# A change to a kernel

A Trainium2 kernel in raw Bass. Each change is traced through the code before it is run; then its result is given, and at the end why.

## The inputs

From the reference program:

~~~python
kernel_name = 'mk_conv_attn_hybrid_d2_conv_nchw128_r2_171883'
~~~

The reference program's inputs, by name, type and shape:

~~~text
x: float32 [4, 64, 32, 32]
L0_conv_wq: float32 [32, 64]
L0_conv_wk: float32 [32, 64]
L0_conv_wv: float32 [32, 64]
L0_conv_wo: float32 [64, 32]
L1_attn_Wq: float32 [64, 512]
L1_attn_Wk: float32 [64, 512]
L1_attn_Wv: float32 [64, 512]
L1_attn_Wo: float32 [512, 64]
L1_ffn_W: float32 [64, 64]
L1_ffn_V: float32 [64, 64]
L1_ffn_gamma: float32 [64]
L1_ffn_beta: float32 [64]
~~~

## The kernel

This version passes the check below. Parts that the changes do not touch are left out, as marked.

~~~python
import concourse.bass as bass
from concourse import mybir
from contextlib import ExitStack
B, C, N = 4, 64, 1024
MC = 32
H, D = 8, 64
P = 128
NT = N // P
CW = 512
NC = N // CW
TPC = CW // P
HEADS = B * H
PO = C + 1
CONV_ITEMS, ATTN_ITEMS = NT * NC, 9
PAIRS = H // 2
UNITS = B + B * PAIRS
ITEMS = B * CONV_ITEMS + B * H * ATTN_ITEMS
HALVES = B * NC + B * H * NC
ST_RING, MX_RING, P_RING, E_RING, Q_RING = 3, 2, 10, 10, 3
LAG = 6
# ... lines 21 to 27 stand in the diff
NEG = -1e30
ATTN_RUNS = [
    [(0, 0, 4, 0)],
    [(1, 1, 3, 0), (3, 3, 1, 3)],
# ... lines 32 to 41 left out
ATTN_MAXES = [
# ... lines 43 to 68 left out
LN1_PACE = (1, 4)
LN1_APPLY_SLOT = (27, 92, 148, 220)
KEY_SLOTS = ((35, 37), (100, 104), (154, 158), (226, 230))
MATRIX_SLOTS = (0, 2, 16, 18)
# ... lines 73 to 79 stand in the diff
    return i // CONV_ITEMS if i < CONV_ITEMS * B else B + (i - CONV_ITEMS * B) // (2 * ATTN_ITEMS)
def batch_of(v):
    return v if v < B else (v - B) // PAIRS
def runs_of(i):
    n = i - first_slot(unit_of(i))
    return [(n % NT, n // NT * TPC, TPC, 0)] if unit_of(i) < B else ATTN_RUNS[n // 2]
# ... lines 86 to 102 left out
def half_of(v, c, r):
    return v * NC + c if v < B else B * NC + (v - B) * 2 * NC + 2 * c + r
CLOSED_BY = [(v, c, 0, first_slot(v) + NT * (c + 1) - 1) for v in range(B) for c in range(NC)] \
    + [(v, c, r, first_slot(v) + 2 * ATTN_ITEM_OF_HALF[c] + r) for v in range(B, UNITS) for c in range(NC)
# ... lines 107 to 112 left out
PREPS = sorted((g, v, k) for v in range(UNITS) for k, g in enumerate(prep_slots(v)))
AUXES = sorted(
    [(-40, 0, "conv_matrix", 0)]
    + [(g, 0, "max_transpose_half", c) for c, g in enumerate(CONV_MAXT_SLOTS_0)]
    + [(first_slot(v) + (CONV_MAXT_SLOT if v < B else ATTN_MAXT_SLOT), 0, "max_transpose", v)
       for v in range(1, UNITS)]
    + [(first_slot(v) + s, 1, "project", 4 * v + k) for v in range(B)
       for k, s in enumerate({0: PROJECT_SLOTS_0, 1: PROJECT_SLOTS_1}.get(v, PROJECT_SLOTS))]
    + [(first_slot(v) + (CONV_VALUES_SLOT if v else CONV_VALUES_SLOT_0), 1, "conv_values", v) for v in range(B)]
    + [(first_slot(v) + s, 1, "queries", 2 * v + c) for v in range(B, UNITS)
       for c, s in enumerate(QUERY_SLOTS_1 if v == B else QUERY_SLOTS)]
    + [(first_slot(v) + s, 1, "values", 2 * v + c) for v in range(B, UNITS)
       for c, s in enumerate(ATTN_VALUES_SLOTS)]
    + [(g, 2, "matrix", k) for k, g in enumerate(MATRIX_SLOTS)]
# ... lines 127 to 133 stand in the diff
    while m < len(PREPS):
        n = 1 if PREPS[m][1] < B else 2
        if PREPS[m][0] == g:
            found.append(tuple(range(m, m + n)))
        m += n
    return found
def auxes_at(g):
    return [m for m, step in enumerate(AUXES) if step[0] == g]
# ... lines 142 to 147 left out
def rows(r):
    return slice(r * C, (r + 1) * C)
def build(nc, x_cm, x_tm, conv_w, conv_vo, attn_w, ffn, gb, const, out):
    f32, f16, bf16, i32 = mybir.dt.float32, mybir.dt.float16, mybir.dt.bfloat16, mybir.dt.int32
    ALU, ACT, AX = mybir.AluOpType, mybir.ActivationFunctionType, mybir.AxisListType.X
    SCALE = float(D) ** -0.5
    ctx = ExitStack()
    with ctx:
        def sb(name, shape, dt=f32):
            return ctx.enter_context(nc.sbuf_tensor(name, shape, dt))
        def sem(name):
            return ctx.enter_context(nc.semaphore(name))
        xc = sb("x_channels", [P, B * N])
        x16 = sb("x_split", [P, B * N], f16)
        tok = sb("tokens", [P, NT * B * C])
# ... lines 163 to 170 left out
        ffn_w = sb("ffn_weights", [P, 2, P])
        gbt = sb("gamma_beta", [P, 2])
        cst = sb("constants", [P, CONST_COLS])
# ... lines 174 to 195 left out
        scaled = sb("scaled_outputs", [P, NC, TPC, C])
        rden = sb("reciprocal_denominators", [P, NC, TPC])
# ... lines 198 to 200 left out
        mrow0 = [sb(f"first_minus_max_rows{i}", [TPC, P], f16) for i in range(2)]
# ... lines 202 to 208 left out
        mv = sb("ln3_mean_var", [P, NT * B, 2])
        rstd = sb("ln3_rstd", [P, NT * B])
        var_eps = sb("ln3_var_eps", [P, NT * B])
        nwt = sb("ln3_newton_scratch", [P, NT * B])
        xd = sb("ln_centred", [P, NT, C])
# ... lines 214 to 222 stand in the diff
        probs_flat = e32[:].rearrange("p r c -> p (r c)")
# ... lines 224 to 230 stand in the diff
        act_table = sb("function_of_a_constant", [P, 1])
        flag = sb("not_solved", [1, 2], i32)
        zseq = sb("seq_pre_activation", [P, 2])
        diff = x16[:].bitcast(f32)
# ... lines 235 to 246 stand in the diff
        s_tok = sem("tokens_loaded")
        s_w = sem("attn_weights_loaded")
        s_cst = sem("constants_loaded")
        s_ffn = sem("ffn_loaded")
# ... lines 251 to 259 left out
        s_aux_used = sem("aux_used")
# ... lines 261 to 268 left out
        s_scaled = sem("outputs_scaled")
        s_added = sem("outputs_added")
# ... lines 271 to 275 left out
        s_l3 = sem("ln3_ready")
        s_l3t = sem("ln3_third_batch_ready")
        s_tr = sem("ln3_transposes_in_psum")
        s_trc = sem("ln3_transposes_copied")
        s_t2 = sem("token_transposes_in_psum")
        s_t2c = sem("token_transposes_copied")
# ... lines 282 to 290 left out
        s_y = sem("sweep_chunks")
# ... lines 292 to 298 left out
        s_out = sem("out_added")
# ... lines 300 to 304 left out
        def chunk(y, k):
            return y[:, k // 2, 1 + (k % 2) * CW:1 + (k % 2 + 1) * CW]
        def of_heads(t, r):
            return t[:].rearrange("p (g r c) -> p g r c", r=2, g=H // 2)[:, :, r, :]
        def aux_by_pair():
            return AUX[:, 0:H // 2 * C].rearrange("p (g c) -> p g c", c=C)
        def link(ins):
            CHAIN[0] += 1
            ins.then_inc(s_chain, 1)
# ... lines 314 to 319 stand in the diff
        def pe_conv_prep(m):
            _, v, k = PREPS[m]
            if m >= MX_RING:
                nc.tensor.wait_ge(s_prep_used, m - MX_RING + 1)
            o, q = MX[m % MX_RING], q_hi[v % Q_RING]
            if k == 0:
                nc.tensor.wait_ge(s_aux_used, AUX_OF["project", 4 * v + 3] + 1)
# ... lines 327 to 329 left out
        def pe_max_masks(m):
            _, v, k = PREPS[m]
            nc.tensor.wait_ge(s_prep_used, m + 2 - MX_RING)
            for r in range(2):
                opened = False
                for t, j0, tiles, at in ATTN_MAXES[k // 2][0]:
                    if j0 + tiles - 1 == t:
                        end = (at + tiles) * P
                        nc.tensor.matmul(MX[(m + r) % MX_RING][:, end - P:end], identbf[:], masks[:, 1, :],
                                         start=not opened, stop=False, skip_group_check=True)
                        opened = True
        def pe_maxes(m):
            _, v, k = PREPS[m]
            b, q = batch_of(v), q_hi[v % Q_RING]
            if k == 0:
                nc.tensor.wait_ge(s_aux_used, AUX_OF["queries", 2 * v + 1] + 1)
# ... lines 346 to 395 left out
        def pe_values(i):
# ... lines 397 to 399 left out
            if n == 0:
                nc.tensor.wait_ge(s_aux_used, values_ready(v))
# ... lines 402 to 405 left out
            for item, (j, t0, tiles, at) in value_runs(i):
                for k in range(tiles):
                    c, t = (t0 + k) // TPC, (t0 + k) % TPC
                    half = half_of(v, c, r)
                    opens = half not in OPENED
                    if opens:
                        OPENED.add(half)
                        if half >= 2:
                            nc.tensor.wait_ge(s_scaled, half - 1)
                    cols, dst = slice((at + k) * P, (at + k + 1) * P), OT[half % 2][:, t * PO:t * PO + PO]
                    if whole(item):
                        ins = nc.tensor.matmul(dst, e32[:, item % E_RING, cols], v32[v % 2][:, j, r, :],
                                               start=opens, stop=True, skip_group_check=True)
                        continue
                    hi, lo = p_hi[:, item % P_RING, cols], p_lo[:, item % P_RING, cols]
                    nc.tensor.matmul(dst, hi, v_hi[v % 2][:, j, r, :], start=opens, stop=False,
                                     skip_group_check=True)
                    nc.tensor.matmul(dst[:, 0:C], hi, v_lo[v % 2][:, j, r, :], start=False, stop=False,
                                     skip_group_check=True)
# ... lines 425 to 435 stand in the diff
            if m:
                nc.tensor.wait_ge(s_aux_used, m)
            if what == "conv_matrix":
                nc.tensor.wait_ge(s_cvo, 16)
                ins = nc.tensor.matmul(AUX[:, 0:C], cvo[:, 0:P], cvo[:, P:P + C], start=True, stop=True)
            elif what == "max_transpose_half":
                nc.tensor.wait_ge(s_rowmax, k + 1)
                ins = nc.tensor.transpose(AUX[0:TPC, 0:P], m8[0][:, k * TPC:(k + 1) * TPC],
                                          cst[:, K_IDENT:K_IDENT + P])
            elif what == "project":
# ... lines 446 to 448 left out
                cols = slice(j // 2 * P, (j // 2 + 1) * P)
                x = x16[:, v * N + j % 2 * CW:v * N + (j % 2 + 1) * CW]
                ins = pe_split_product(AUX[:], (cw_hi[:, cols], cw_lo[:, cols]), (x, x))
            elif what == "max_transpose":
                nc.tensor.wait_ge(s_rowmax, k + 2)
                tiles = NT if k < B else 2 * NT
                ins = nc.tensor.transpose(AUX[0:tiles, 0:P], m8[k % 2][:, 0:tiles], cst[:, K_IDENT:K_IDENT + P])
            elif what == "conv_values":
                for j in range(NT):
                    x = x16[:, k * N + j * P:k * N + (j + 1) * P]
                    ins = pe_split_product(AUX[:, j * C:(j + 1) * C], (x, x), (wov_hi[:], wov_lo[:]))
            elif what == "queries":
# ... lines 461 to 464 left out
                if v == B and c == 0:
                    nc.tensor.wait_ge(s_aux_used, AUX_OF["matrix", 3] + 1)
                x = xs[:, b * N + c * CW:b * N + (c + 1) * CW]
                ins = pe_split_product(AUX[:], (a_hi[:, g * P:(g + 1) * P], a_lo[:, g * P:(g + 1) * P]), (x, x))
            elif what == "values":
# ... lines 470 to 472 left out
                for t in range(TPC):
                    x = xs[:, b * N + (c * TPC + t) * P:b * N + (c * TPC + t + 1) * P]
                    ins = pe_split_product(AUX[:, t * P:(t + 1) * P], (x, x), w)
            elif what == "matrix":
# ... lines 477 to 480 left out
                for pair in range(H // 2):
                    if k < 2:
                        ins = nc.tensor.matmul(AUX[:, pair * C:(pair + 1) * C], wqT[r:r + C, pair, :],
                                               wkT[r:r + C, pair, 0:C], start=True, stop=True)
                    else:
                        ins = nc.tensor.matmul(AUX[:, pair * C:(pair + 1) * C], wvT[r:r + C, pair, :],
                                               wo[r:r + C, pair, :], start=True, stop=True)
            elif what == "keys":
                if k % 2 == 0:
                    nc.tensor.wait_ge(s_xt, k // 2 + 1)
                for t in range(TPC):
                    ins = nc.tensor.transpose(AUX[:, t * P:(t + 1) * P],
                                              xh[:, k % 2 * TPC + t, :, :].rearrange("p a c -> p (a c)"),
# ... lines 494 to 506 stand in the diff
            pe_aux(0)
            pe.wait_ge(s_cws, 1)
            for g in range(FIRST_SLOT, LAST_SLOT):
# ... lines 510 to 527 left out
                if len(items) == 2:
                    pe_score_masks(g)
                for m in pairs:
                    pe_maxes(m)
# ... lines 532 to 550 stand in the diff
                        pe.wait_ge(s_wx16, k + 1)
                    pe.wait_ge(s_y, 4 * w + k + 1)
                    yp = y16[w % 2][:, k // 2, (k % 2) * CW:(k % 2) * CW + CW]
                    nc.tensor.matmul(V_BANKS[k][:], ident16[:], wx16[:, k * CW:(k + 1) * CW], start=True, stop=False)
                    nc.tensor.matmul(V_BANKS[k][:], v16[:], yp, start=False, stop=True).then_inc(s_v, 1)
            for w in range(FULL_SWEEPS):
                for k in range(4):
                    pe.wait_ge(s_y, 4 * (HALF_SWEEPS + w) + k + 1)
                    yp = y32[w % 2][:, k // 2, (k % 2) * CW:(k % 2) * CW + CW]
                    nc.tensor.matmul(V_BANKS[k][:], ffn_w[:, 1, :], yp, start=True, stop=True).then_inc(s_v, 1)
            pe.wait_ge(s_dm, 1)
            nc.tensor.transpose(FLAG_BANK[0:1, 0:P], dmax[:, 4:5], cst[:, K_IDENT:K_IDENT + P]).then_inc(s_dmt, 1)
            pe.wait_ge(s_flag, 1)
            f = pe.value_load(flag[0:1, 0:1], min_val=0, max_val=1)
            yl = y32[FULL_SWEEPS % 2]
            with pe.If(f > 0):
                with pe.Fori(0, N) as t:
                    pe.wait_ge(s_sy, t + 1)
                    nc.tensor.matmul(SEQ_BANK[:, 0:2], ffn_w[:, 1, :],
                                     yl[:, :, bass.ds(t, 1)].rearrange("p a b -> p (a b)"),
                                     start=True, stop=True).then_inc(s_sv, 1)
        def act_item(i):
# ... lines 573 to 577 left out
            o, scale = ST[i % ST_RING], 1.0 if unit_of(i) < B else SCALE
# ... lines 579 to 584 left out
        def act_aux(m):
# ... lines 586 to 589 left out
            if what == "conv_matrix":
                nc.scalar.activation(wov_hi[:], AUX[:, 0:C], ACT.Copy).then_inc(s_aux_cast, 1)
            elif what == "project":
                v, j = k // 4, k % 4
                if j < 2:
                    nc.scalar.activation(cxs[:, v * N + j * CW:v * N + (j + 1) * CW], AUX[:], ACT.Identity,
                                         bias=cst[:, K_IDENT:K_IDENT + 1]).then_inc(s_aux_cast, 1)
                else:
                    nc.scalar.activation(q_hi[v % Q_RING][:, j % 2 * CW:(j % 2 + 1) * CW], AUX[:],
                                         ACT.Copy).then_inc(s_aux_cast, 1)
            elif what == "conv_values":
                if k >= 2:
                    nc.scalar.wait_ge(s_values, first_slot(k - 1))
                x = AUX[:].rearrange("p (t c) -> p t c", c=C)
                nc.scalar.activation(v32[k % 2][:, :, 0, 0:C], x, ACT.Copy)
                nc.scalar.activation(v_hi[k % 2][:, :, 0, 0:C], x, ACT.Copy).then_inc(s_aux_cast, 1)
            elif what == "values":
                v, c = k // 2, k % 2
                nc.scalar.wait_ge(s_values, first_slot(v - 1))
                x, tiles = AUX[:].rearrange("p (t r c) -> p t r c", r=2, c=C), slice(c * TPC, (c + 1) * TPC)
                nc.scalar.activation(v32[v % 2][:, tiles, :, 0:C], x, ACT.Copy)
                nc.scalar.activation(v_hi[v % 2][:, tiles, :, 0:C], x, ACT.Copy).then_inc(s_aux_cast, 1)
            elif what == "queries":
                nc.scalar.activation(q_hi[k // 2 % Q_RING][:, k % 2 * CW:(k % 2 + 1) * CW], AUX[:],
                                     ACT.Copy).then_inc(s_aux_cast, 1)
            elif what == "matrix":
                nc.scalar.activation(of_heads(a_hi if k < 2 else pr_hi, k % 2), aux_by_pair(),
                                     ACT.Copy).then_inc(s_aux_cast, 1)
            elif what == "keys":
# ... lines 619 to 628 stand in the diff
            act.dma_start(cst[:], const).then_inc(s_cst, 16)
            act.dma_start(aw[:].rearrange("p w g c -> p (w g c)"), attn_w).then_inc(s_w, 16)
            act.wait_ge(s_cst, 16)
            nc.scalar.activation(act_table[:], cst[:, 0:1], ACT.Exp)
            act_aux(0)
            for g in range(FIRST_SLOT, LAST_SLOT):
                for m in auxes_at(g):
                    act_aux(m)
# ... lines 637 to 653 stand in the diff
                    act.wait_ge(s_v, 4 * w + k + 1)
                    if w >= 1:
                        act.wait_ge(s_v, min(4 * w + k + 1, 4 * (w - 1) + k + 2))
                    nc.scalar.activation(dst[:, k // 2, 1 + (k % 2) * CW:1 + (k % 2) * CW + CW],
                                         V_BANKS[k][:], ACT.Sigmoid).then_inc(s_y, 1)
            for w in range(FULL_SWEEPS):
                dst = y32[(w + 1) % 2]
                for k in range(4):
                    act.wait_ge(s_z, 4 * w + k + 1)
                    nc.scalar.activation(dst[:, k // 2, 1 + (k % 2) * CW:1 + (k % 2) * CW + CW],
                                         zsw[:, k, :], ACT.Sigmoid).then_inc(s_y, 1)
            act.wait_ge(s_flag, 1)
            f = act.value_load(flag[0:1, 0:1], min_val=0, max_val=1)
            yl = y32[FULL_SWEEPS % 2]
            with act.If(f > 0):
                with act.Fori(0, N) as t:
                    act.wait_ge(s_sz, t + 1)
                    nc.scalar.activation(yl[:, :, bass.ds(t + 1, 1)].rearrange("p a b -> p (a b)"), zseq[:],
                                         ACT.Sigmoid).then_inc(s_sy, 1)
        def dve_prep(m):
            _, v, k = PREPS[m]
            o = MX[m % MX_RING]
# ... lines 676 to 679 left out
            else:
                _, blocks, at, step = ATTN_MAXES[k // 2]
                n = TPC // blocks
                a = amx[v % 2][:, k % 2, :]
                dst = a[:, at:at + (n - 1) * step + 1:step] if n > 1 else a[:, at:at + 1]
                nc.vector.reduce_max(dst, o[:].rearrange("p (n w) -> p n w", n=n), AX).then_inc(s_prep_used, 1)
# ... lines 686 to 698 left out
        def dve_max_rows(m):
            what, k = AUXES[m][2:]
            if what == "max_transpose_half":
                nc.vector.wait_ge(s_aux, m + 1)
                nc.vector.tensor_scalar(mrow0[k][:], AUX[0:TPC, 0:P], -1.0, None, ALU.mult).then_inc(s_aux_used, 1)
# ... lines 704 to 706 left out
            nc.vector.tensor_scalar(mrow[k % 2][0:tiles, :], AUX[0:tiles, 0:P], -1.0, None,
                                    ALU.mult).then_inc(s_aux_used, 1)
        def dve_aux(m):
# ... lines 710 to 712 left out
            if what == "conv_matrix":
                nc.vector.tensor_tensor(out=wov_lo[:], in0=AUX[:, 0:C], in1=wov_hi[:],
                                        op=ALU.subtract).then_inc(s_aux_used, 1)
            elif what == "project":
                v, j = k // 4, k % 4
                if j < 2:
                    a = cxs[64:96, v * N + j * CW:v * N + (j + 1) * CW]
                    nc.vector.tensor_tensor(out=a, in0=AUX[64:96, :], in1=a, op=ALU.subtract).then_inc(s_aux_used, 1)
                else:
                    a = q_hi[v % Q_RING][96:P, j % 2 * CW:(j % 2 + 1) * CW]
                    nc.vector.tensor_tensor(out=a, in0=AUX[96:P, :], in1=a, op=ALU.subtract).then_inc(s_aux_used, 1)
            elif what == "matrix":
                hi, lo = (of_heads(x, k % 2) for x in ((a_hi, a_lo) if k < 2 else (pr_hi, pr_lo)))
                nc.vector.tensor_tensor(out=lo, in0=aux_by_pair(), in1=hi, op=ALU.subtract).then_inc(s_aux_used, 1)
            elif what == "conv_values":
                nc.vector.tensor_tensor(out=v_lo[k % 2][:, :, 0, :], in0=AUX[:].rearrange("p (t c) -> p t c", c=C),
                                        in1=v_hi[k % 2][:, :, 0, 0:C], op=ALU.subtract).then_inc(s_aux_used, 1)
            elif what == "values":
                v, tiles = k // 2, slice(k % 2 * TPC, (k % 2 + 1) * TPC)
                nc.vector.tensor_tensor(out=v_lo[v % 2][:, tiles, :, :],
                                        in0=AUX[:].rearrange("p (t r c) -> p t r c", r=2, c=C),
                                        in1=v_hi[v % 2][:, tiles, :, 0:C], op=ALU.subtract).then_inc(s_aux_used, 1)
            elif what == "queries":
                v, cols = k // 2, slice(k % 2 * CW, (k % 2 + 1) * CW)
                nc.vector.tensor_tensor(out=q_lo[v % Q_RING][:, cols], in0=AUX[:], in1=q_hi[v % Q_RING][:, cols],
                                        op=ALU.subtract).then_inc(s_aux_used, 1)
            elif what == "keys":
                cols = slice(k * CW, (k + 1) * CW)
                nc.vector.tensor_tensor(out=xs_lo[:, cols], in0=AUX[:], in1=xs_hi[:, cols],
# ... lines 742 to 748 stand in the diff
            po = OT[i][:, 0:TPC * PO].rearrange("p (t c) -> p t c", c=PO)
            nc.vector.reciprocal(rden[:, i, :], po[:, :, C:PO].rearrange("p t c -> p (t c)")).then_inc(s_recip, 1)
            if half >= 2:
                nc.vector.wait_ge(s_added, half - 1)
            nc.vector.wait_ge(s_recip, half + 1)
            nc.vector.tensor_tensor(out=scaled[:, i, :, :], in0=po[:, :, 0:C],
                                    in1=rden[:, i, :].unsqueeze(2).to_broadcast([P, TPC, C]),
                                    op=ALU.mult).then_inc(s_scaled, 1)
        def dve_rsqrt_start(r, v):
            link(nc.vector.tensor_scalar(r.bitcast(i32), v.bitcast(i32), -0.5, 1597463007.0, ALU.mult, ALU.add))
        def dve_newton(r, v, w, ready=None):
            link(nc.vector.tensor_tensor(out=w, in0=r, in1=v, op=ALU.mult))
            link(nc.vector.scalar_tensor_tensor(out=w, in0=w, scalar=-0.5, in1=r, op0=ALU.mult, op1=ALU.mult))
            ins = nc.vector.scalar_tensor_tensor(out=r, in0=w, scalar=1.5, in1=r, op0=ALU.add, op1=ALU.mult)
            if ready is None:
                link(ins)
            else:
                ins.then_inc(ready, 1)
        def dve_ln1(group, step):
            b0, b1 = LN1_GROUPS[group]
            cols = slice(b0 * NT, b1 * NT)
            if step == 0:
                nc.vector.wait_ge(s_added, b1 * NC)
# ... lines 772 to 786 left out
        def dve_ln3_tile(b, t, first):
            if first:
                nc.vector.wait_ge(s_added, (B + (b + 1) * H) * NC)
            link(nc.vector.bn_stats(stats3[:, t, :], tok[:, (t * B + b) * C:(t * B + b + 1) * C]))
            link(nc.vector.bn_aggr(mv[:, t * B + b, :], stats3[:, t, :]))
        def ln3_views(b0, b1, t0, t1):
            return (x[:].rearrange("p (t b) -> p t b", b=B)[:, t0:t1, b0:b1] for x in (var_eps, rstd, nwt))
        def ln3_rstd(step, b0, b1, t0=0, t1=NT, ready=None):
            v, r, w = ln3_views(b0, b1, t0, t1)
            if step == 0:
                link(nc.vector.tensor_scalar_add(v, mv4[:, t0:t1, b0:b1, 1], LN_EPS))
                dve_rsqrt_start(r, v)
            else:
                dve_newton(r, v, w, ready if step == 3 else None)
        def ln3_views_of_half(k, b0, b1):
            tiles = slice(k * TPC, (k + 1) * TPC)
            shape = [P, TPC, b1 - b0, C]
            x, y = (a[:].rearrange("p (t b c) -> p t b c", b=B, c=C)[:, tiles, b0:b1, :] for a in (tok, xh3))
            mean = mv4[:, tiles, b0:b1, 0:1].to_broadcast(shape)
            scale = rstd[:].rearrange("p (t b) -> p t b", b=B)[:, tiles, b0:b1].unsqueeze(3).to_broadcast(shape)
            return x, y, mean, scale
        def dve_norms(g):
            for group in range(len(LN1_GROUPS)):
                step, off = divmod(g - LN1_SLOT[group], LN1_PACE[group])
                if off == 0 and 0 <= step < LN1_STEPS:
                    dve_ln1(group, step)
            for b in range(B - 1):
                t, odd = divmod(g - LN3_SLOT[b], 2)
                if 0 <= t < NT and not odd:
                    dve_ln3_tile(b, t, t == 0)
# ... lines 817 to 835 stand in the diff
            link(nc.vector.tensor_copy(cw_hi[:], cw[:]))
            nc.vector.tensor_tensor(out=cw_lo[:], in0=cw[:], in1=cw_hi[:], op=ALU.subtract).then_inc(s_cws, 1)
            dve.wait_ge(s_x[0], 32)
            link(nc.vector.tensor_copy(x16[:, 0:N], xc[:, 0:N]))
            nc.vector.tensor_tensor(out=x16[C:P, 0:N], in0=xc[C:P, 0:N], in1=x16[C:P, 0:N],
                                    op=ALU.subtract).then_inc(s_x16, 1)
            dve_aux(0)
            dve.wait_ge(s_cst, 16)
            nc.vector.tensor_copy(ident16[:], cst[:, K_IDENT:K_IDENT + P])
            nc.vector.tensor_copy(identbf[:], cst[:, K_IDENT:K_IDENT + P])
            nc.vector.tensor_copy(masks[:].rearrange("p a c -> p (a c)"), cst[:, K_MASK_T:K_MASK_T + 2 * P])
            for i in range(2):
# ... lines 848 to 850 left out
                ins = nc.vector.memset(y16[i][:, :, 0:1], 0.0)
            ins.then_inc(s_init, 1)
            for g in range(FIRST_SLOT, LAST_SLOT):
                for half in HALVES_AT.get(g, ()):
                    dve_scale(half)
                for m in auxes_at(g):
                    if AUXES[m][2] in ("max_transpose", "max_transpose_half"):
# ... lines 858 to 863 left out
                        dve_rowmax_half(c)
                for v in range(1, UNITS):
                    if g == prep_slots(v)[-1]:
                        dve_rowmax(v)
# ... lines 868 to 882 stand in the diff
            avg = BN_BANK
            nc.vector.tensor_copy(bwk[:, 0:1], avg[:, 0:1])
            nc.vector.tensor_tensor(out=bwk[:, 1:2], in0=bmv[:, 0:1], in1=avg[:, 0:1], op=ALU.subtract)
            nc.vector.tensor_scalar_add(bwk[:, 2:3], avg[:, 1:2], 1e-5).then_inc(s_bn3, 1)
            dve.wait_ge(s_bn3, 1)
            link(nc.vector.scalar_tensor_tensor(out=bwk[:, 3:4], in0=bwk[:, 1:2], scalar=bwk[:, 1:2], in1=bwk[:, 2:3],
                                                op0=ALU.mult, op1=ALU.add))
            r, t = bwk[:, 4:5], bwk[:, 7:8]
            nc.vector.tensor_scalar(bwk[:, 2:3], bwk[:, 3:4], -0.5, None, ALU.mult)
            dve_rsqrt_start(r, bwk[:, 3:4])
            for _ in range(3):
                link(nc.vector.scalar_tensor_tensor(out=t, in0=r, scalar=r, in1=bwk[:, 2:3],
                                                    op0=ALU.mult, op1=ALU.mult))
                link(nc.vector.scalar_tensor_tensor(out=r, in0=t, scalar=1.5, in1=r, op0=ALU.add, op1=ALU.mult))
            link(nc.vector.tensor_tensor(out=bwk[:, 5:6], in0=bwk[:, 4:5], in1=gbt[:, 0:1], op=ALU.mult))
            link(nc.vector.tensor_tensor(out=bwk[:, 7:8], in0=bwk[:, 5:6], in1=bwk[:, 0:1], op=ALU.mult))
            nc.vector.tensor_tensor(out=bwk[:, 6:7], in0=gbt[:, 1:2], in1=bwk[:, 7:8],
                                    op=ALU.subtract).then_inc(s_bn5, 1)
# ... lines 901 to 921 stand in the diff
                    dve.wait_ge(s_v, 4 * (HALF_SWEEPS + w) + k + 1)
                    if w:
                        dve.wait_ge(s_y, 4 * (HALF_SWEEPS + w) + k + 1)
# ... lines 925 to 933 stand in the diff
            nc.vector.reduce_max(dmax[:, 4:5], dmax[:, 0:4], AX).then_inc(s_dm, 1)
            dve.wait_ge(s_dmt, 1)
            link(nc.vector.reduce_max(dmax[0:1, 5:6], FLAG_BANK[0:1, 0:P], AX))
# ... lines 937 to 939 left out
            with dve.If(f > 0):
                nc.vector.memset(diff[:, 0:1], 0.0).then_inc(s_sy, 1)
                wx2 = wx[:].rearrange("p (a n) -> p a n", a=2)
                with dve.Fori(0, N) as t:
                    dve.wait_ge(s_sv, t + 1)
                    nc.vector.tensor_tensor(out=zseq[:], in0=SEQ_BANK[:, 0:2],
                                            in1=wx2[:, :, bass.ds(t, 1)].rearrange("p a b -> p (a b)"),
                                            op=ALU.add).then_inc(s_sz, 1)
# ... lines 948 to 955 stand in the diff
            nc.gpsimd.tensor_copy(x16[:, b * N:(b + 1) * N], xc[:, b * N:(b + 1) * N]).then_inc(s_xh, 1)
            nc.gpsimd.wait_ge(s_xh, b)
            nc.gpsimd.tensor_tensor(out=x16[C:P, b * N:(b + 1) * N], in0=xc[C:P, b * N:(b + 1) * N],
                                    in1=x16[C:P, b * N:(b + 1) * N], op=ALU.subtract).then_inc(s_x16, 1)
        def pool_low(i):
            nc.gpsimd.wait_ge(s_probs, i + 1)
            nc.gpsimd.tensor_tensor(out=p_lo[:, i % P_RING, :], in0=e32[:, i % E_RING, :],
                                    in1=p_hi[:, i % P_RING, :], op=ALU.subtract).then_inc(s_rest, 1)
        def pool_add(half):
            v, c, _, _ = CLOSED_BY[half]
            b = batch_of(v)
            nc.gpsimd.wait_ge(s_scaled, half + 1)
            if half:
                nc.gpsimd.wait_ge(s_added, half)
            dst = tok3[:, c * TPC:(c + 1) * TPC, b * C:(b + 1) * C]
            nc.gpsimd.tensor_tensor(out=dst, in0=scaled[:, half % 2, :, :], in1=dst, op=ALU.add).then_inc(s_added, 1)
# ... lines 972 to 976 left out
        def pool_ln1(b):
            tiles = slice(b * NT, (b + 1) * NT)
            nc.gpsimd.wait_ge(s_rstd1, 1 if b == 0 else 2)
            nc.gpsimd.wait_ge(s_added, (b + 1) * NC)
            if b:
                nc.gpsimd.wait_ge(s_aux, AUX_OF["keys", 2 * b - 1] + 1)
            pool_link(nc.gpsimd.tensor_tensor(out=xd[:], in0=tok3[:, :, b * C:(b + 1) * C],
                                              in1=mv1[:, tiles, 0:1].to_broadcast([P, NT, C]), op=ALU.subtract))
            for r in range(2):
                ins = nc.gpsimd.tensor_tensor(out=xh[:, :, r, :], in0=xd[:],
                                              in1=rstd1[:, tiles].unsqueeze(2).to_broadcast([P, NT, C]), op=ALU.mult)
            pool_link(ins)
            nc.gpsimd.memset(xh[:, :, :, 0:1], 1.0).then_inc(s_xt, 1)
        def pool_ln3(k, b0, b1, done):
            x, y, mean, scale = ln3_views_of_half(k, b0, b1)
            pool_link(nc.gpsimd.tensor_tensor(out=y, in0=x, in1=mean, op=ALU.subtract))
            nc.gpsimd.tensor_tensor(out=y, in0=y, in1=scale, op=ALU.mult).then_inc(done, 1)
        @block.gpsimd
        def _(pool):
# ... lines 996 to 998 left out
            for i, t in enumerate((wqT, wkT, wvT)):
                shape = [P, H // 2, 2, C]
                nc.gpsimd.tensor_tensor(out=t[:].rearrange("p g (k c) -> p g k c", k=2),
                                        in0=aw[:, i].unsqueeze(2).to_broadcast(shape),
                                        in1=aw[:, i, :, 0:1].unsqueeze(2).to_broadcast(shape),
                                        op=ALU.subtract).then_inc(s_wt, 1)
            pool_split_x(2)
            pool_split_x(3)
            pool.wait_ge(s_x16, B)
# ... lines 1008 to 1014 stand in the diff
                for b in range(B):
                    if g == LN1_APPLY_SLOT[b]:
                        pool_ln1(b)
                if g == LN3_PAIR_SLOT + 8:
                    pool.wait_ge(s_rstd3, 1)
                    pool.wait_ge(s_added, (B + 2 * H) * NC)
                if g == LN3_THIRD_SLOT + 8:
                    pool.wait_ge(s_rstd3, 2)
                    pool.wait_ge(s_added, (B + 3 * H) * NC)
                for k in range(NC):
                    if g == LN3_PAIR_SLOT + 8 + 4 * k:
                        pool_ln3(k, 0, 2, s_l3)
                    if g == LN3_THIRD_SLOT + 8 + 4 * k:
                        pool_ln3(k, 2, 3, s_l3t)
            ya, yb = y32[(FULL_SWEEPS - 1) % 2], y32[FULL_SWEEPS % 2]
            for k in range(4):
                pool.wait_ge(s_y, 4 * (HALF_SWEEPS + FULL_SWEEPS) + k + 1)
                nc.gpsimd.tensor_tensor(out=diff[:, k * CW:(k + 1) * CW], in0=chunk(ya, k), in1=chunk(yb, k),
                                        op=ALU.subtract).then_inc(s_df, 1)
        @block.sync
        def _(sp):
            sp.dma_start(cw[:], conv_w).then_inc(s_cw, 16)
            sp.dma_start(xc[0:C, 0:N], x_cm[0]).then_inc(s_x[0], 16)
            sp.dma_start(cvo[:], conv_vo).then_inc(s_cvo, 16)
            for b in range(1, B):
                for r in range(2):
                    sp.dma_start(xc[r * C:(r + 1) * C, b * N:(b + 1) * N], x_cm[b]).then_inc(s_x[b], 16)
            sp.dma_start(tok[:], x_tm).then_inc(s_tok, 16)
            sp.dma_start(ffn_w[:], ffn).then_inc(s_ffn, 16)
            sp.dma_start(gbt[:], gb).then_inc(s_ffn, 16)
            for m, (_, _, what, k) in enumerate(AUXES):
                if what == "max_transpose_half":
                    sp.wait_ge(s_aux_used, m + 1)
                    sp.dma_start(q_hi[0][0:1, k * CW:(k + 1) * CW], mrow0[k][:]).then_inc(s_maxrow, 16)
                elif what == "max_transpose":
                    sp.wait_ge(s_aux_used, m + 1)
# ... lines 1051 to 1053 left out
                elif what == "keys" and k % 2:
                    sp.wait_ge(s_aux_used, m + 1)
                    cols = slice(k // 2 * N, (k // 2 + 1) * N)
                    sp.dma_start(xs[0:C, cols], xs_hi[0:C, cols]).then_inc(s_xs, 16)
                    sp.dma_start(xs[C:P, cols], xs_lo[C:P, cols]).then_inc(s_xs, 16)
            def store(k):
                sp.dma_start(out[(k // 2) * P:(k // 2 + 1) * P, (k % 2) * CW:(k % 2 + 1) * CW],
                             outt[:, k * CW:(k + 1) * CW]).then_inc(s_store, 16)
            for k in range(4):
                sp.wait_ge(s_out, k + 1)
# ... lines 1064 to 1067 left out
            with sp.If(f > 0):
                for k in range(4):
                    sp.wait_ge(s_out, 4 + k + 1)
# ... lines 1071 to 1122 left out
~~~

## The check

Each version is built for the chip and then run in the instruction-level simulator with its race detector on. The run must end, and the outputs must be finite and agree with the reference within bounds. A version can fail by a data race, a semaphore race, a deadlock, NaN or inf, wrong values, a read of memory that it has not written, or a refusal by the build. The simulator fills memory that was never written with NaN and refuses most reads of bytes that still belong to an earlier tile.

## Change 1, to the kernel above

~~~diff
--- before.py
+++ after.py
@@ -21,7 +21,7 @@
 CONV_WHOLE, ATTN_WHOLE = 4, 6
 LN_EPS = 1e-5
 HALF_SWEEPS = 5
-FULL_SWEEPS = 6
+FULL_SWEEPS = 5
 RESIDUAL_LIMIT = 2.0 ** -19
 K_IDENT, K_AVG, K_MASK_T, K_MASK_R = 0, 128, 256, 384
 CONST_COLS = 512
@@ -73,7 +73,8 @@
 LN3_SLOT = (143, 215, 287)
 LN3_PAIR_SLOT = 233
 LN3_THIRD_SLOT = 305
-LN3_TRANSPOSE_SLOTS, WX_SLOTS, TOKEN_SLOTS = (248, 256), (252, 262), (266, 270)
+LN3_TRANSPOSE_SLOTS, WX_SLOTS = (248, 256, 350), (252, 262, 352)
+LAST_STATS_SLOT = 346
 def first_slot(v):
     return CONV_ITEMS * v if v < B else CONV_ITEMS * B + 2 * ATTN_ITEMS * (v - B)
 def unit_of(i):
@@ -127,7 +128,6 @@
     + [(g, 3, "keys", 2 * b + c) for b in range(B) for c, g in enumerate(KEY_SLOTS[b])]
     + [(g, 4, "ln3_transpose", k) for k, g in enumerate(LN3_TRANSPOSE_SLOTS)]
     + [(g, 4, "wx", k) for k, g in enumerate(WX_SLOTS)]
-    + [(g, 4, "token_transpose", k) for k, g in enumerate(TOKEN_SLOTS)]
 )
 def preps_at(g):
     found, m = [], 0
@@ -214,9 +214,9 @@
         xh = sb("ln_out", [P, NT, 2, C])
         xh3 = sb("ln3_tokens", [P, NT * B * C])
         xh3T = sb("ln3_channels", [P, 2 * N])
-        t2T = sb("tokens_channels", [P, 2 * N])
+        t2T = sb("tokens_channels", [P, 2 * CW])
         wx = xc[:, 2 * N:4 * N]
-        wx_raw = xc[:, 0:N]
+        wx_raw = xc[:, 0:2 * N]
         wx16 = sb("wx_fp16", [P, 2 * N], f16)
         v16 = sb("v_fp16", [P, P], f16)
         y16 = [sb(f"y_fp16_{i}", [P, 2, N + 1], f16) for i in range(2)]
@@ -224,7 +224,7 @@
         y32 = [probs_flat[:, i * 2 * (N + 1):(i + 1) * 2 * (N + 1)].rearrange("p (a n) -> p a n", a=2)
                for i in range(2)]
         zsw = x16[:].bitcast(f32).rearrange("p (k c) -> p k c", k=4)
-        bst = sb("bn_stats", [P, 4, 6])
+        bst = sb("bn_stats", [P, 8, 6])
         bmv = sb("bn_mean_var", [P, 2])
         bwk = sb("bn_scratch", [P, 8])
         dmax = sb("last_step_max", [P, 6])
@@ -235,12 +235,11 @@
         outt = xh3T
         banks = [ctx.enter_context(nc.psum_tensor(f"bank{i}", [P, CW], f32)) for i in range(8)]
         ST, MX, OT, AUX = banks[0:3], banks[3:5], banks[5:7], banks[7]
-        LN_BANKS = {2: MX[0], 3: MX[1]}
-        WX_BANKS = {2: ST[1], 3: ST[2]}
-        T2_BANKS = {2: ST[0], 3: AUX}
-        BN_BANK = OT[0]
+        LN_BANKS, WX_BANKS, BN_BANK = (MX[0], OT[1]), (ST[2], AUX), OT[0]
         V_BANKS = [MX[0], MX[1], OT[1], OT[0]]
-        FLAG_BANK, SEQ_BANK = ST[0], ST[1]
+        T2_BANKS = [ST[0], ST[1], OT[1], MX[1]]
+        FLAG_BANK, SEQ_BANK = MX[0], MX[1]
+        HW = CW // 2
         s_x = [sem(f"x_loaded_{b}") for b in range(B)]
         s_cw = sem("conv_weights_loaded")
         s_cvo = sem("conv_value_weights_loaded")
@@ -314,6 +313,10 @@
             nc.vector.wait_ge(s_chain, CHAIN[0])
         tok3 = tok[:].rearrange("p (t m) -> p t m", t=NT)
         mv4 = mv[:].rearrange("p (t b) s -> p t b s", b=B)
+        def wx_parts(k):
+            if k < 3:
+                return [(slice(k * CW, (k + 1) * CW), wx_raw[:, k * CW:(k + 1) * CW])]
+            return [(slice(k * CW + h * HW, k * CW + (h + 1) * HW), WX_BANKS[h][:, 0:HW]) for h in range(2)]
         def pe_split_product(o, stationary, moving):
             nc.tensor.matmul(o, stationary[0], moving[0], start=True, stop=False)
             return nc.tensor.matmul(o, stationary[1], moving[1], start=False, stop=True)
@@ -425,11 +428,12 @@
                     ins = nc.tensor.matmul(dst, lo, v_hi[v % 2][:, j, r, :], start=False, stop=True,
                                            skip_group_check=True)
             ins.then_inc(s_values, 1)
+        def pe_transpose(dst, source, k, t):
+            g = ((k % 2) * TPC + t) * B * C + (k // 2) * P
+            return nc.tensor.transpose(dst[:, t * P:(t + 1) * P], source[:, g:g + P], cst[:, K_IDENT:K_IDENT + P])
         def pe_transposes(dst, source, k):
             for t in range(TPC):
-                g = ((k % 2) * TPC + t) * B * C + (k // 2) * P
-                ins = nc.tensor.transpose(dst[:, t * P:(t + 1) * P], source[:, g:g + P],
-                                          cst[:, K_IDENT:K_IDENT + P])
+                ins = pe_transpose(dst, source, k, t)
             return ins
         def pe_aux(m):
             _, _, what, k = AUXES[m]
@@ -494,13 +498,13 @@
                                               cst[:, K_IDENT:K_IDENT + P])
             elif what == "ln3_transpose":
                 nc.tensor.wait_ge(s_l3, k + 1)
+                if k == 2:
+                    nc.tensor.wait_ge(s_l3t, 1)
                 ins = pe_transposes(AUX, xh3, k)
             elif what == "wx":
                 if k == 0:
                     nc.tensor.wait_ge(s_ffn, 32)
                 ins = nc.tensor.matmul(AUX[:], ffn_w[:, 0, :], xh3T[:, k * CW:(k + 1) * CW], start=True, stop=True)
-            else:
-                ins = pe_transposes(AUX, tok, k)
             ins.then_inc(s_aux, 1)
         @block.tensor
         def _(pe):
@@ -532,19 +536,25 @@
                 if len(items) == 2:
                     pe_scores(g)
             pe.wait_ge(s_l3t, 2)
-            for k in (2, 3):
-                pe.wait_ge(s_l3, k + 1)
-                pe_transposes(LN_BANKS[k], xh3, k).then_inc(s_tr, 1)
-                if k == 2:
-                    pe_transposes(T2_BANKS[2], tok, 2).then_inc(s_t2, 1)
-                pe.wait_ge(s_trc, k - 1)
-                nc.tensor.matmul(WX_BANKS[k][:], ffn_w[:, 0, :], xh3T[:, k * CW:(k + 1) * CW],
+            for t in range(TPC):
+                pe.wait_ge(s_l3, 4 + t)
+                ins = pe_transpose(LN_BANKS[t // 2], xh3, 3, t)
+                if t % 2:
+                    ins.then_inc(s_tr, 1)
+            pe.wait_ge(s_aux_used, len(AUXES))
+            for h in range(2):
+                pe.wait_ge(s_trc, h + 1)
+                nc.tensor.matmul(WX_BANKS[h][:, 0:HW], ffn_w[:, 0, :], xh3T[:, 3 * CW + h * HW:3 * CW + (h + 1) * HW],
                                  start=True, stop=True).then_inc(s_wxp, 1)
+            for k in (3, 2):
+                pe_transposes(T2_BANKS[k], tok, k).then_inc(s_t2, 1)
             pe.wait_ge(s_bn1, 1)
             nc.tensor.matmul(BN_BANK[:, 0:2], cst[:, K_AVG:K_AVG + P], bmv[:], start=True, stop=True) \
                 .then_inc(s_bn2, 1)
-            pe_transposes(T2_BANKS[3], tok, 3).then_inc(s_t2, 1)
+            for k in range(2):
+                pe_transposes(T2_BANKS[k], tok, k).then_inc(s_t2, 1)
             pe.wait_ge(s_bn3, 1)
+            pe.wait_ge(s_t2c, 2)
             for w in range(HALF_SWEEPS):
                 for k in range(4):
                     if w == 0:
@@ -619,10 +629,8 @@
                 nc.scalar.activation(xs_hi[:, k * CW:(k + 1) * CW], AUX[:], ACT.Copy).then_inc(s_aux_cast, 1)
             elif what == "ln3_transpose":
                 nc.scalar.activation(xh3T[:, k * CW:(k + 1) * CW], AUX[:], ACT.Copy).then_inc(s_aux_used, 1)
-            elif what == "wx":
+            else:
                 nc.scalar.activation(wx_raw[:, k * CW:(k + 1) * CW], AUX[:], ACT.Copy).then_inc(s_aux_used, 1)
-            else:
-                nc.scalar.activation(t2T[:, k * CW:(k + 1) * CW], AUX[:], ACT.Copy).then_inc(s_aux_used, 1)
         @block.scalar
         def _(act):
             act.dma_start(xc[C:P, 0:N], x_cm[0]).then_inc(s_x[0], 16)
@@ -637,17 +645,19 @@
                 for i in items_at(g):
                     act_item(i)
             nc.scalar.activation(act_table[:], cst[:, 0:1], ACT.Sigmoid)
-            for k in (2, 3):
-                act.wait_ge(s_tr, k - 1)
-                nc.scalar.activation(xh3T[:, k * CW:(k + 1) * CW], LN_BANKS[k][:], ACT.Copy).then_inc(s_trc, 1)
-            for k in (2, 3):
-                act.wait_ge(s_t2, k - 1)
-                nc.scalar.activation(t2T[:, k * CW:(k + 1) * CW], T2_BANKS[k][:], ACT.Copy).then_inc(s_t2c, 1)
+            for h in range(2):
+                act.wait_ge(s_tr, h + 1)
+                nc.scalar.activation(xh3T[:, 3 * CW + h * HW:3 * CW + (h + 1) * HW], LN_BANKS[h][:, (2 * h) * P:(2 * h + 2) * P],
+                                     ACT.Copy).then_inc(s_trc, 1)
+            for k in (3, 2):
+                act.wait_ge(s_t2, 4 - k)
+                nc.scalar.activation(t2T[:, (k - 2) * CW:(k - 1) * CW], T2_BANKS[k][:], ACT.Copy).then_inc(s_t2c, 1)
             act.wait_ge(s_bn5, 1)
             for k in range(4):
-                src = wx_raw[:, k * CW:(k + 1) * CW] if k < 2 else WX_BANKS[k][:]
-                nc.scalar.activation(y16[0][:, k // 2, 1 + (k % 2) * CW:1 + (k % 2) * CW + CW],
-                                     src, ACT.Sigmoid, scale=bwk[:, 5:6], bias=bwk[:, 6:7]).then_inc(s_y, 1)
+                for cols, src in wx_parts(k):
+                    ins = nc.scalar.activation(y16[0][:, k // 2, 1 + cols.start - k // 2 * N:1 + cols.stop - k // 2 * N],
+                                               src, ACT.Sigmoid, scale=bwk[:, 5:6], bias=bwk[:, 6:7])
+                ins.then_inc(s_y, 1)
             for w in range(HALF_SWEEPS):
                 dst = y16[(w + 1) % 2] if w < HALF_SWEEPS - 1 else y32[0]
                 for k in range(4):
@@ -742,7 +752,8 @@
                                         op=ALU.subtract).then_inc(s_aux_used, 1)
             elif what == "wx":
                 nc.vector.wait_ge(s_aux_used, m + 1)
-                nc.vector.bn_stats(bst[:, k, :], wx_raw[:, k * CW:(k + 1) * CW])
+                for h in range(2):
+                    nc.vector.bn_stats(bst[:, 2 * k + h, :], wx_raw[:, (2 * k + h) * HW:(2 * k + h + 1) * HW])
         def dve_scale(half):
             nc.vector.wait_ge(s_values, CLOSED_BY[half][3] + 1)
             i = half % 2
@@ -817,19 +828,22 @@
             for slot, b0, b1 in ((LN3_PAIR_SLOT, 0, 2), (LN3_THIRD_SLOT, 2, 3)):
                 if g - slot in (0, 2, 4, 6):
                     ln3_rstd((g - slot) // 2, b0, b1, ready=s_rstd3)
-        def last_batch(c):
-            nc.vector.wait_ge(s_added, half_of(UNITS - 1, c, 1) + 1)
+            if g == LAST_STATS_SLOT:
+                nc.vector.wait_ge(s_added, half_of(UNITS - 1, 0, 1) + 1)
+                last_stats(0)
+            if 0 < g - LAST_STATS_SLOT <= 4:
+                ln3_rstd(g - LAST_STATS_SLOT - 1, B - 1, B, 0, TPC)
+            if g == LAST_STATS_SLOT + 5:
+                x, y, mean, scale = ln3_views_of_half(0, B - 1, B)
+                link(nc.vector.tensor_tensor(out=y, in0=x, in1=mean, op=ALU.subtract))
+                nc.vector.tensor_tensor(out=y, in0=y, in1=scale, op=ALU.mult).then_inc(s_l3, 1)
+        def last_stats(c):
             for t in range(c * TPC, (c + 1) * TPC):
                 ins = nc.vector.bn_stats(stats3[:, t, :], tok[:, (t * B + B - 1) * C:(t + 1) * B * C])
             link(ins)
             for t in range(c * TPC, (c + 1) * TPC):
                 ins = nc.vector.bn_aggr(mv[:, t * B + B - 1, :], stats3[:, t, :])
             link(ins)
-            for step in range(4):
-                ln3_rstd(step, B - 1, B, c * TPC, (c + 1) * TPC)
-            x, y, mean, scale = ln3_views_of_half(c, B - 1, B)
-            link(nc.vector.tensor_tensor(out=y, in0=x, in1=mean, op=ALU.subtract))
-            nc.vector.tensor_tensor(out=y, in0=y, in1=scale, op=ALU.mult).then_inc(s_l3, 1)
         @block.vector
         def _(dve):
             dve.wait_ge(s_cw, 16)
@@ -868,15 +882,24 @@
                 for m in auxes_at(g):
                     dve_aux(m)
                 dve_norms(g)
-            nc.vector.tensor_copy(v16[:], ffn_w[:, 1, :])
-            last_batch(0)
-            last_batch(1)
+            dve.wait_ge(s_added, HALVES - 1)
+            dve.wait_ge(s_scaled, HALVES)
+            dst = tok3[:, TPC:NT, (B - 1) * C:B * C]
+            link(nc.vector.tensor_tensor(out=dst, in0=scaled[:, (HALVES - 1) % 2, :, :], in1=dst, op=ALU.add))
+            last_stats(1)
+            for step in range(4):
+                ln3_rstd(step, B - 1, B, TPC, NT)
+            for t in range(TPC, NT):
+                n = t * B + B - 1
+                nc.vector.tensor_scalar(xh3[:, n * C:(n + 1) * C], tok[:, n * C:(n + 1) * C], mv[:, n, 0:1],
+                                        rstd[:, n:n + 1], ALU.subtract, ALU.mult).then_inc(s_l3, 1)
             for i in range(2):
                 nc.vector.memset(y32[i][:, :, 0:1], 0.0)
+            nc.vector.tensor_copy(v16[:], ffn_w[:, 1, :])
             dve.wait_ge(s_wxp, 1)
-            nc.vector.bn_stats(bst[:, 2, :], WX_BANKS[2][:])
+            nc.vector.bn_stats(bst[:, 6, :], WX_BANKS[0][:, 0:HW])
             dve.wait_ge(s_wxp, 2)
-            link(nc.vector.bn_stats(bst[:, 3, :], WX_BANKS[3][:]))
+            link(nc.vector.bn_stats(bst[:, 7, :], WX_BANKS[1][:, 0:HW]))
             nc.vector.bn_aggr(bmv[:], bst[:].rearrange("p k c -> p (k c)")).then_inc(s_bn1, 1)
             dve.wait_ge(s_bn1, 1)
             dve.wait_ge(s_bn2, 1)
@@ -901,21 +924,22 @@
             dve.wait_ge(s_bn5, 1)
             for dst, done in ((wx16, s_wx16), (wx, s_wx)):
                 for k in range(4):
-                    dve.wait_ge(s_y, k + 1)
-                    src = wx_raw[:, k * CW:(k + 1) * CW] if k < 2 else WX_BANKS[k][:]
-                    nc.vector.tensor_scalar(dst[:, k * CW:(k + 1) * CW], src, bwk[:, 5:6], bwk[:, 6:7],
-                                            ALU.mult, ALU.add).then_inc(done, 1)
+                    if k == 3 and dst is wx16:
+                        dve.wait_ge(s_y, 4)
+                    for cols, src in wx_parts(k):
+                        ins = nc.vector.tensor_scalar(dst[:, cols], src, bwk[:, 5:6], bwk[:, 6:7], ALU.mult, ALU.add)
+                    ins.then_inc(done, 1)
             ya, yb = y32[(FULL_SWEEPS - 1) % 2], y32[FULL_SWEEPS % 2]
             ALL = 4 * (HALF_SWEEPS + FULL_SWEEPS)
             def out_add(k):
-                dve.wait_ge(s_y, ALL + k + 1)
-                nc.vector.tensor_tensor(out=outt[:, k * CW:(k + 1) * CW], in0=t2T[:, k * CW:(k + 1) * CW],
+                nc.vector.tensor_tensor(out=outt[:, k * CW:(k + 1) * CW], in0=T2_BANKS[k][:] if k < 2 else t2T[:, (k - 2) * CW:(k - 1) * CW],
                                         in1=chunk(yb, k), op=ALU.add).then_inc(s_out, 1)
             def step_max(k):
                 dve.wait_ge(s_df, k + 1)
                 return nc.vector.tensor_reduce(out=dmax[:, k:k + 1], in_=diff[:, k * CW:(k + 1) * CW], axis=AX,
                                                op=ALU.max, apply_absolute_value=True)
             dve.wait_ge(s_wx, 4)
+            dve.wait_ge(s_t2, 4)
             dve.wait_ge(s_t2c, 2)
             for w in range(FULL_SWEEPS):
                 for k in range(4):
@@ -925,9 +949,11 @@
                     nc.vector.tensor_tensor(out=zsw[:, k, :], in0=V_BANKS[k][:], in1=wx[:, k * CW:(k + 1) * CW],
                                             op=ALU.add).then_inc(s_z, 1)
                     if w == FULL_SWEEPS - 1 and k == 2:
+                        dve.wait_ge(s_y, ALL + 1)
                         out_add(0)
             step_max(0)
             for k in range(1, 4):
+                dve.wait_ge(s_y, ALL + k + 1)
                 out_add(k)
                 ins = step_max(k)
             link(ins)
@@ -948,8 +974,7 @@
                 dve.wait_ge(s_sy, N + 1)
                 dve.wait_ge(s_store, 4 * 16)
                 for k in range(4):
-                    nc.vector.tensor_tensor(out=outt[:, k * CW:(k + 1) * CW], in0=t2T[:, k * CW:(k + 1) * CW],
-                                            in1=chunk(yb, k), op=ALU.add).then_inc(s_out, 1)
+                    out_add(k)
         def pool_split_x(b):
             nc.gpsimd.wait_ge(s_x[b], 32)
             nc.gpsimd.wait_ge(s_x16, b)
@@ -1008,7 +1033,8 @@
             pool.wait_ge(s_tok, 16)
             for g in range(0, LAST_SLOT):
                 for half in HALVES_AT.get(g, ()):
-                    pool_add(half)
+                    if half < HALVES - 1:
+                        pool_add(half)
                 for i in items_at(g):
                     if not whole(i):
                         pool_low(i)
~~~

### Trace

1. Hunks in order.
- FULL_SWEEPS goes 6 to 5.
- ln3_transpose and wx gain a third auxiliary slot (350, 352); token_transpose auxes go; LAST_STATS_SLOT is 346.
- t2T is halved; wx_raw widens to `xc[:, 0:2 * N]`; bst has 8 groups.
- LN, WX, T2, FLAG and SEQ banks are reassigned; HW = 256.
- `wx_parts` and `pe_transpose` are added.
- pe_aux: ln3_transpose k=2 also waits s_l3t; the token branch goes.
- PE tail: per-tile transposes, half-width wx, T2 order 3, 2, 0, 1, wait s_t2c.
- ACT tail matches; its token copy goes.
- DVE: statistics of the last batch's first half move into slots 346–351; a DVE add replaces the last pool_add; the wx16 waits shrink; out_add reads PSUM for k < 2.
- Pool skips half 71.

2. Does slot 346 wait for a scaling that DVE issues later? `dve.wait`-style line: `wait_ge(s_added, half_of(UNITS - 1, 0, 1) + 1)`. UNITS = 20, v = 19: 8 + 60 + 0 + 1 = 69, so s_added >= 70. first_slot(19) = 64 + 18*15 = 334. The closing item is 334 + 2*ATTN_ITEM_OF_HALF[0] + 1. Rows 0–3 of the causal triangle hold 10 blocks; the first two printed runs hold 4 + 4, so item 2 is the likely closer, giving 339, and 339 + LAG = 345. HALVES_AT is left out. LN3_SLOT 287 waits for the half closed by item 279 with offset at most 8 in passing code; here 346 - 339 = 7. An offset of LAG + 1 fits both, and dve_scale precedes dve_norms in a slot. Not closed by a printed line, but consistent.

3. PE stalls at slot 350 on `wait_ge(s_l3, k + 1)` = 3, which DVE gives at slot 351. Does DVE need PE meanwhile? Slots 347–350 run ln3_rstd steps 0..3 with only s_chain waits; 351 runs two tensor_tensors. Halves 70, 71 close at items 350, 351, so their scaling comes after 355. DVE's own aux at 350 is ln3_transpose, for which no printed DVE branch exists; the head of dve_aux (710–712) is unseen, and a wait on s_aux there would matter. ACT does no cast increment for this kind, and its `s_aux_used` comes straight from ACT. ACT waiting at 350 stops no DVE step before 351. No cycle in the printed lines.

4. Slot 352, wx k=2: PE waits s_aux_used, ACT copies AUX to xc columns 1024..1535, DVE waits `s_aux_used, m + 1` and reads 1024..1535 as groups 4, 5. ITEMS = 64 + 288 = 352, with halves scaled after slot 355, so the loops reach 352. Are xc's batch-1 bytes still being read? The split of batch 1 raises s_x16, long before the PE products whose results ACT casts; batch 1 is dead by then. wx lies in 2N:4N, disjoint.

5. s_l3 has two incrementers. Pool gives 1 and 2 (slots 241, 245); DVE gives 3, then 4..7. Could DVE's increment meet PE's waits for 1 or 2? DVE first needs s_added >= 70, which needs PE values issued after PE passed slots 248 and 256. Ordered. The tail's waits 4 + t count DVE's tiles in order.

6. DVE after the loop: s_added >= HALVES - 1 = 71 means Pool finished half 70, so both adds into tok are in series. `scaled[:, 1]` is covered by s_scaled >= 72. The add is linked before last_stats(1), whose aggregates are linked before ln3_rstd. Step 3 links because ready is None. Then `tensor_scalar` uses `mv[:, n, 0:1]` and `rstd[:, n:n + 1]`, n = 4*t + 3: both fp32 [P, 1] operands, legal per the Trainium skill's VectorE page (same dtype). No other printed wait asks s_added for 72.

7. PE tail. t=0,1 write MX[0] columns 0..255 after s_l3 4, 5; t=2,3 write OT[1] columns 256..511. ACT reads `LN_BANKS[h][:, (2 * h) * P:(2 * h + 2) * P]`: 0..255 and 256..511, matching. OT[1] was last read by dve_scale(71), ahead of s_l3. s_tr rises at t = 1 and 3. Batch 2's second half: s_l3t >= 2. PE's wait `s_aux_used, len(AUXES)` frees AUX; ST[2] (item 350) was read by ACT before its s_trc increments. xh3T columns 1536 + h*256 are written by ACT before s_trc h + 1.

8. T2 transposes: k=3 into MX[1], k=2 into OT[1]. ACT's second LN read of OT[1] ended at s_trc 2, already waited for. tok is complete, since s_l3 = 7 follows the DVE add. ACT waits `4 - k`: 1, 2, matching the issue order, and writes t2T 512..1023, then 0..511. k=0,1 fill ST[0], ST[1], bringing s_t2 to 4; DVE waits 4 before out_add. The Trainium skill's PSUM page says two engines on one bank and quadrant collide even at other addresses; ST[0] and ST[1] get no later PE write, since FLAG and SEQ moved to MX[0], MX[1].

9. Sweep banks. MX[1] and OT[1] are overwritten only after `pe.wait_ge(s_t2c, 2)`; MX[0] after s_trc; OT[0] after s_bn3, behind all reads of avg. FLAG in MX[0] follows s_dm, after DVE's last V read. SEQ in MX[1] follows s_flag.

10. WX in PSUM: PE fills ST[2], AUX; DVE's bn_stats follows s_wxp 1, 2; ACT's sigmoid follows s_bn5, so after DVE's statistics. DVE's conversion of k=3 waits s_y >= 4, so ACT has left both banks; the wx pass comes later on the same queue. For k < 3 both only read `wx_raw`. y16 indices: k=3 gives 1 + 512..768 and 769..1024, correct. bst is 0..5 plus 6, 7, all written, equal counts of 256.

11. Five full sweeps: final state y32[1], previous y32[0]; every user computes these from FULL_SWEEPS. ALL = 40; s_y totals 4 + 20 + 20 = 44, which meets ALL + 4. At w = 4, k = 2 the wait is 41, given by ACT from s_z 17, already sent. Does one sweep fewer spoil values? The difference is still tested against RESIDUAL_LIMIT, and the sequential branch repairs a miss; its out_add calls need no s_y since s_sy = N + 1 is awaited. ST[0], ST[1] and t2T still hold the tokens.

12. y32 memset over e32: PE's values through s_values precede s_scaled 72, and low parts were consumed by those values. v16's copy still precedes s_bn3. No space growth.

13. Weighing: every new bank and buffer reuse has a closing wait. The riskiest is the slot 346–352 interleaving, closed as far as printed by dve_scale preceding dve_norms and by chain-only waits in 347–351; a deadlock from unseen HALVES_AT or the dve_aux head is the residue. The riskiest new access, T2 in OT[1], is closed by `pe.wait_ge(s_trc, h + 1)` at h = 1. The forecast is a pass.

Verdict before the run: it passes the check (chance of passing: 83 in 100).

### Result

The version passed the check.

## Why change 1 passed

A near version failed with a data race:

~~~text
PsumBankConflict: PSUM bank conflict (core 0): Activation READ(bank3) and the earlier PE WRITE(bank3) both use PSUM bank 3, partitions 0-31, and nothing orders them: the earlier instruction is PE instruction #6393 and engine Activation is only synchronized with PE instructions through #6391.
Prior Instruction I-7511 :  PE Matmult wait:S[ln3_ready]>=7 out=[dt.float32@bank3_set+384:[[512, 128], [1, 128]]] in=[dt.float32@constants_set:[[512, 128], [1, 128]], dt.float32@ln3_tokens_set+1920:[[2048, 128], [1, 128]]] start_tensor_calc=True stop_tensor_calc=True is_transpose=True tile_size=(128, 128) tile_position=(0, 0)  update:S[ln3_transposes_in_psum]++1
[cut]
~~~

From that version to this one (the hunks that bear on the fault; 5 others are left out):

~~~diff
--- before.py
+++ after.py
@@ -236,7 +236,7 @@
         banks = [ctx.enter_context(nc.psum_tensor(f"bank{i}", [P, CW], f32)) for i in range(8)]
         ST, MX, OT, AUX = banks[0:3], banks[3:5], banks[5:7], banks[7]
-        LN_BANK, WX_BANK, BN_BANK = MX[0], ST[2], OT[0]
+        LN_BANKS, WX_BANKS, BN_BANK = (MX[0], OT[1]), (ST[2], AUX), OT[0]
         V_BANKS = [MX[0], MX[1], OT[1], OT[0]]
-        T2_BANKS = [ST[0], ST[1], AUX, MX[1]]
+        T2_BANKS = [ST[0], ST[1], OT[1], MX[1]]
         FLAG_BANK, SEQ_BANK = MX[0], MX[1]
         HW = CW // 2
@@ -535,21 +539,21 @@
             for t in range(TPC):
                 pe.wait_ge(s_l3, 4 + t)
-                ins = pe_transpose(LN_BANK, xh3, 3, t)
+                ins = pe_transpose(LN_BANKS[t // 2], xh3, 3, t)
                 if t % 2:
                     ins.then_inc(s_tr, 1)
+            pe.wait_ge(s_aux_used, len(AUXES))
             for h in range(2):
                 pe.wait_ge(s_trc, h + 1)
-                cols = slice(h * HW, (h + 1) * HW)
-                nc.tensor.matmul(WX_BANK[:, cols], ffn_w[:, 0, :], xh3T[:, 3 * CW + h * HW:3 * CW + (h + 1) * HW],
+                nc.tensor.matmul(WX_BANKS[h][:, 0:HW], ffn_w[:, 0, :], xh3T[:, 3 * CW + h * HW:3 * CW + (h + 1) * HW],
                                  start=True, stop=True).then_inc(s_wxp, 1)
-            pe_transposes(T2_BANKS[3], tok, 3).then_inc(s_t2, 1)
+            for k in (3, 2):
+                pe_transposes(T2_BANKS[k], tok, k).then_inc(s_t2, 1)
             pe.wait_ge(s_bn1, 1)
             nc.tensor.matmul(BN_BANK[:, 0:2], cst[:, K_AVG:K_AVG + P], bmv[:], start=True, stop=True) \
                 .then_inc(s_bn2, 1)
-            pe.wait_ge(s_aux_used, len(AUXES))
-            for k in range(3):
+            for k in range(2):
                 pe_transposes(T2_BANKS[k], tok, k).then_inc(s_t2, 1)
             pe.wait_ge(s_bn3, 1)
-            pe.wait_ge(s_t2c, 1)
+            pe.wait_ge(s_t2c, 2)
             for w in range(HALF_SWEEPS):
                 for k in range(4):
@@ -644,13 +648,15 @@
             for h in range(2):
                 act.wait_ge(s_tr, h + 1)
-                nc.scalar.activation(xh3T[:, 3 * CW + h * HW:3 * CW + (h + 1) * HW], LN_BANK[:, h * HW:(h + 1) * HW],
+                nc.scalar.activation(xh3T[:, 3 * CW + h * HW:3 * CW + (h + 1) * HW], LN_BANKS[h][:, (2 * h) * P:(2 * h + 2) * P],
                                      ACT.Copy).then_inc(s_trc, 1)
-            act.wait_ge(s_t2, 1)
-            nc.scalar.activation(t2T[:], T2_BANKS[3][:], ACT.Copy).then_inc(s_t2c, 1)
+            for k in (3, 2):
+                act.wait_ge(s_t2, 4 - k)
+                nc.scalar.activation(t2T[:, (k - 2) * CW:(k - 1) * CW], T2_BANKS[k][:], ACT.Copy).then_inc(s_t2c, 1)
             act.wait_ge(s_bn5, 1)
             for k in range(4):
-                src = wx_raw[:, k * CW:(k + 1) * CW] if k < 3 else WX_BANK[:]
-                nc.scalar.activation(y16[0][:, k // 2, 1 + (k % 2) * CW:1 + (k % 2) * CW + CW],
-                                     src, ACT.Sigmoid, scale=bwk[:, 5:6], bias=bwk[:, 6:7]).then_inc(s_y, 1)
+                for cols, src in wx_parts(k):
+                    ins = nc.scalar.activation(y16[0][:, k // 2, 1 + cols.start - k // 2 * N:1 + cols.stop - k // 2 * N],
+                                               src, ACT.Sigmoid, scale=bwk[:, 5:6], bias=bwk[:, 6:7])
+                ins.then_inc(s_y, 1)
             for w in range(HALF_SWEEPS):
                 dst = y16[(w + 1) % 2] if w < HALF_SWEEPS - 1 else y32[0]
~~~

The easiest place to break is the tail where PE transposes four tiles while ACT already copies the first two. ACT's first copy waits only `act.wait_ge(s_tr, h + 1)`, that is s_tr 1, raised by tile t = 1. PE then goes on to t = 2 and t = 3 with no wait on ACT.

The passing version writes those tiles with `pe_transpose(LN_BANKS[t // 2], xh3, 3, t)`: t = 0, 1 go to MX[0] and t = 2, 3 to OT[1]. ACT reads `LN_BANKS[h]`, so the overlap touches two banks.

The near version wrote all four into `LN_BANK`, MX[0], which is `banks[3]`. Its message names bank3, the wait `ln3_ready` >= 7 (4 + 3), offset 384 and source offset 1920 = 7*256 + 128, all fitting t = 3. PE #6393 is then t = 3, and #6391, through which ACT is synchronised, is likely t = 1. ACT's instruction is cut; it is likely the first half's copy of columns 0 to 255.

The columns are disjoint, yet the message counts bank and partitions 0-31. The Trainium skill's PSUM page states the same rule: two engines on one bank and quadrant collide even at different addresses.

The trace in hindsight. The forecast was right. Step 7 decided it: it placed t = 0, 1 in MX[0] and t = 2, 3 in OT[1]. It checked that columns match, but did not ask whether PE still writes a bank that ACT reads; step 8 cites the bank rule only for the token banks. The reason was therefore present but not drawn out.

The counts hold on recount: 334, s_added 70, s_y 44, wait 41.

Steps 2 and 3 rested on left-out lines: HALVES_AT, ATTN_ITEM_OF_HALF and the head of dve_aux. The pass settles their doubt about a deadlock at slots 346 to 352 for the simulated run. Chip behaviour is not run.

To carry over. When a change lets one engine start copying part of a PSUM tile while PE still fills the rest, check that the two parts lie in different banks, because disjoint columns of one bank and quadrant still conflict.
